# A change to a kernel

A Trainium2 kernel in raw Bass. Each change is traced through the code before it is run; then its result is given, and at the end why.

## The inputs

From the reference program:

~~~python
kernel_name = 'mk_seq_postln_d2_jaxref_r8_f1d74d'
~~~

The reference program's inputs, by name, type and shape:

~~~text
L0_attn_hidden_states: float32 [2, 2048, 128]
L0_attn_conv_w: float32 [128, 4]
L0_attn_Wq: float32 [128, 64]
L0_attn_Wk: float32 [128, 64]
L0_attn_Wv: float32 [128, 128]
L0_attn_Wb: float32 [128, 4]
L0_attn_Wg: float32 [128, 128]
L0_attn_norm_w: float32 [32]
L0_attn_Wo: float32 [128, 128]
L0_ffn_gate_w: float32 [128, 8]
L0_ffn_w1: float32 [8, 128, 512]
L0_ffn_b1: float32 [8, 512]
L0_ffn_w2: float32 [8, 512, 128]
L0_ffn_b2: float32 [8, 128]
L1_attn_wq_w: float32 [128, 128]
L1_attn_wq_b: float32 [128]
L1_attn_wk_w: float32 [128, 128]
L1_attn_wk_b: float32 [128]
L1_attn_wv_w: float32 [128, 128]
L1_attn_wv_b: float32 [128]
L1_attn_wo_w: float32 [128, 128]
L1_attn_wo_b: float32 [128]
L1_ffn_Wr: float32 [128, 8]
L1_ffn_br: float32 [8]
L1_ffn_W1: float32 [8, 128, 256]
L1_ffn_W3: float32 [8, 128, 256]
L1_ffn_W2: float32 [8, 256, 128]
~~~

## The kernel

This version passes the check below. Parts that the changes do not touch are left out, as marked.

~~~python
from contextlib import ExitStack
import concourse.bass as bass
from concourse import mybir
F32 = mybir.dt.float32
U32 = mybir.dt.uint32
I32 = mybir.dt.int32
ALU = mybir.AluOpType
ACT = mybir.ActivationFunctionType
AX = mybir.AxisListType
P = 128
B, L, D = 2, 2048, 128
BLOCKS = B * L // P
PER = BLOCKS // B
H, DK, DV = 4, 16, 32
QK = H * DK
CH = 32
SUB = 16
NC = P // CH
KC = 3
WID = 2 * QK + 2 * D + H
RW = DV + DK
E = 8
# ... lines 23 to 26 left out
def take(nc, name):
    TAKEN.append(nc.alloc_semaphore(name))
    return TAKEN[-1]
# ... lines 30 to 41 left out
LW = D + E + 1
GROUPS = B * PER // 4
QKW = 2 * QK
MAGIC = 1597463007.0
def blocks_of(g):
    n = (g % B) * PER + 4 * (g // B)
    return slice(n, n + 4)
def steps_of(t, g):
    return t[:, 4 * (g // B):4 * (g // B) + 4, g % B]
def span_of(g):
    at = (g % B) * L + (g // B) * 512
    return slice(at, at + 512)
NEWTON = 12
def newton(pool, y, t, x, done, base):
    for i in range(0, NEWTON, 4):
        if i:
            pool.wait_ge(done, base + i)
        pool.tensor_tensor(t, y, y, ALU.mult).then_inc(done, 1)
        pool.wait_ge(done, base + i + 1)
        pool.tensor_tensor(t, t, x, ALU.mult).then_inc(done, 1)
        pool.wait_ge(done, base + i + 2)
        pool.tensor_scalar(t, t, -0.5, 1.5, ALU.mult, ALU.add).then_inc(done, 1)
        pool.wait_ge(done, base + i + 3)
        pool.tensor_tensor(y, y, t, ALU.mult).then_inc(done, 1)
def stage_project(nc, io, sb):
    with ExitStack() as st:
        def tmp(name, shp):
            return st.enter_context(nc.sbuf_tensor(name, shp, F32))
        def sem(name):
            return take(nc, name)
        def bank(name, shp):
# ... lines 73 to 79 stand in the diff
        n2, rn, nt = (tmp(n, [P, 4 * 2 * H]) for n in ("n2", "rn", "nt"))
        kqr = [tmp(f"kqr{i}", [P, 4, QKW]) for i in range(2)]
        kqn = [tmp(f"kqn{i}", [P, 4, 2, H, CH]) for i in range(2)]
        th, beta = tmp("th", [P, 4, H]), tmp("beta", [P, 4, H])
        ga, gb = tmp("ga", [P, 4, H, SUB]), tmp("gb", [P, 4, H, SUB])
        a16 = [tmp(f"a16_{i}", [P, 4, H, SUB]) for i in range(2)]
        cau4, sub8, cau = tmp("cau4", [P, NC, CH]), tmp("sub8", [P, NC, 2]), tmp("cau", [P, CH])
        psX, psV, psG, psE = bank("psX", [P, 4, P]), bank("psV", [P, 4, D]), bank("psG", [P, 512]), bank("psE", [P, 2, 2, P])
# ... lines 88 to 98 stand in the diff
        def kq_of(g):
            return psP[:, :, 0:2 * (QKW + H)].rearrange("p a (j c) -> p a j c", j=2)
        with nc.Block(no_gpsimd_drain=True) as block:
            @block.sync
            def _(sp):
                for g in range(2):
                    sp.dma_start(x[:, blocks_of(g)], x_dram[:, g % B, g // B]).then_inc(x_in[g], 16)
                sp.dma_start(cw[:, :], io["L0_conv_w"][:, :]).then_inc(cw_in, 16)
                for n, c in (("L0_Wk", 0), ("L0_Wq", QK), ("L0_Wb", QKW), ("L0_Wv", QKW + H), ("L0_Wg", QKW + H + D)):
# ... lines 108 to 118 stand in the diff
                def keep_where(ap, base, pattern, mult, op=ALU.is_ge, fill=0.0):
                    nonlocal made
                    pool.wait_ge(const, made)
                    pool.affine_select(out=ap, in_=ap, compare_op=op, fill=fill, base=base, pattern=pattern,
                                       channel_multiplier=mult).then_inc(const, 1)
                    made += 1
                pool.memset(ident[:, :], 0.0).then_inc(const, 1)
                pool.memset(cau4[:, :, :], 1.0).then_inc(const, 1)
                pool.memset(sub8[:, :, :], 1.0).then_inc(const, 1)
                pool.memset(ones_h[:, :], 1.0 / DV).then_inc(const, 1)
                pool.memset(xT[:, :, 0:KC], 0.0).then_inc(const, 1)
                for i in range(2):
                    pool.memset(kqn[i][:, :, :, :, :], 0.0).then_inc(const, 1)
                made = 7
                keep_where(ident[:, :], 0, [[-1, P]], 1, ALU.not_equal, 1.0)
                keep_where(cau4[:, :, :], 0, [[-CH, NC], [0, CH]], 1)
                keep_where(cau4[:, :, :], 0, [[CH, NC], [1, CH]], -1)
                keep_where(sub8[:, :, :], 0, [[-CH, NC], [-SUB, 2]], 1)
                keep_where(sub8[:, :, :], SUB - 1, [[CH, NC], [SUB, 2]], -1)
                keep_where(ones_h[:, :], 0, [[-DV, H]], 1)
                keep_where(ones_h[:, :], DV - 1, [[DV, H]], -1)
                def scale_rows(g):
                    s = blocks_of(g)
                    pool.wait_ge(g_sb, 2 * g + 2)
                    pool.tensor_tensor(ga[:, :, :, :], steps_of(gk, g)[:, :, :, 0:SUB], spread(mb[:, s, :, 0], SUB), ALU.mult).then_inc(a_step, 1)
                    pool.tensor_tensor(gb[:, :, :, :], steps_of(gk, g)[:, :, :, SUB:CH], spread(mb[:, s, :, 1], SUB), ALU.mult).then_inc(a_step, 1)
                    if g >= 2:
                        pool.wait_ge(stored[g % 2], 16 * (g // 2))
                    pool.wait_ge(a_step, 2 * g + 2)
                    pool.tensor_tensor(a16[g % 2][:, :, :, :], ga[:, :, :, :], gb[:, :, :, :], ALU.add).then_inc(a_done, 1)
                    pool.wait_ge(a_done, g + 1)
                for g in range(GROUPS + 2):
                    if g < GROUPS:
# ... lines 152 to 159 stand in the diff
                                           spread(beta[:, :, :].rearrange("p n h -> p (n h)"), 2),
                                           mask_s[:, :].unsqueeze(1).broadcast_to([P, 4 * H, 2]), ALU.mult).then_inc(b_step, 1)
                        pool.wait_ge(b_step, 2 * g + 2)
                    if 1 <= g <= GROUPS:
                        pool.wait_ge(normed, g)
                        pool.tensor_copy(steps_of(vk, g - 1)[:, :, :, DV:RW], kqn[(g - 1) % 2][:, :, 0, :, 0:DK]).then_inc(k_copied, 1)
                    if g >= 2:
                        scale_rows(g - 2)
            @block.tensor
            def _(pe):
                def x_up(g):
                    pe.wait_ge(x_in[g], 16)
                    if g:
                        pe.wait_ge(xT_sb, g)
                    for k in range(4):
                        mm = nc.tensor.transpose(psX[:, k], x[:, blocks_of(g)][:, k], ident[:, :])
                    mm.then_inc(xT_ps, 1)
                def project(g):
                    pe.wait_ge(h_done, g + 1)
                    if g:
                        pe.wait_ge(raw, g)
                        pe.wait_ge(tanhed, g)
                        pe.wait_ge(v_done, g)
                    h = hT[g % 2]
                    for k in range(4):
                        c = (k % 2) * (QKW + H)
                        nc.tensor.matmul(psP[:, k // 2, c:c + QKW + H], h[:, k * P:(k + 1) * P], wall[:, 0:QKW + H],
                                         start=True, stop=True)
                        mm = nc.tensor.matmul(psV[:, k], h[:, k * P:(k + 1) * P], wall[:, QKW + H:QKW + H + D],
                                              start=True, stop=True)
                    mm.then_inc(proj, 1)
                    if g:
                        pe.wait_ge(gate_done, g)
                    nc.tensor.matmul(psG[:, :], wall[:, QKW + H + D:WID], h[:, :], start=True, stop=True).then_inc(gate_ps, 1)
                def kq_up(g, half):
                    pe.wait_ge(normed, g + 1)
                    if 2 * g + half:
                        pe.wait_ge(kq_sb, 2 * g + half)
                    for k in range(2):
                        for a in range(2):
                            mm = nc.tensor.transpose(psE[:, k, a], kqn[g % 2][:, 2 * half + k, a].rearrange("p h c -> p (h c)"), ident[:, :])
                    mm.then_inc(kq_ps, 1)
                def scores(g, pair):
# ... lines 203 to 206 left out
                    for k in range(4):
                        n = blocks_of(g).start + k
                        for c in range(NC):
                            for i in range(2):
                                rows = slice((2 * pair + i) * CH, (2 * pair + i) * CH + DK)
                                mm = nc.tensor.matmul(psF[c * CH:(c + 1) * CH, i, k * 2 * CH:(k + 1) * 2 * CH],
                                                      kqT[rows, n, 0, c * CH:(c + 1) * CH], kqT[rows, n, :, c * CH:(c + 1) * CH],
                                                      start=True, stop=True)
                    mm.then_inc(f_ps, 1)
                pe.wait_ge(const, 14)
                x_up(0)
# ... lines 218 to 227 stand in the diff
                        scores(g - 2, 0)
                    if 1 <= g <= GROUPS:
                        kq_up(g - 1, 1)
                    if g >= 2:
                        scores(g - 2, 1)
            @block.scalar
            def _(act):
                def copy_x(g):
                    act.wait_ge(xT_ps, g + 1)
                    act.activation(xT[:, g % B, KC + 512 * (g // B):KC + 512 * (g // B + 1)], psX[:, :, :].rearrange("p k l -> p (k l)"),
                                   ACT.Copy).then_inc(xT_sb, 1)
                def copy_kq(g, half):
                    act.wait_ge(kq_ps, 2 * g + half + 1)
                    n = blocks_of(g).start + 2 * half
                    act.activation(kqT[:, n:n + 2], psE[:, :, :, :], ACT.Copy).then_inc(kq_sb, 1)
                def copy_scores(g, pair):
# ... lines 244 to 260 stand in the diff
                            act.wait_ge(sums, g)
                        act.activation(sq[:, :, :].rearrange("p (a j) c -> p a j c", a=2), kq_of(g)[:, :, :, 0:QKW], ACT.Square).then_inc(squared, 1)
                        if g >= 2:
                            act.wait_ge(normed, g - 1)
                        act.activation(kqr[g % 2][:, :, :].rearrange("p (a j) c -> p a j c", a=2), kq_of(g)[:, :, :, 0:QKW], ACT.Copy).then_inc(raw, 1)
                        if g:
# ... lines 267 to 294 stand in the diff
                    dve.wait_ge(squared, g + 1)
                    nc.vector.tensor_reduce(n2[:, :], sq[:, :, :].rearrange("p n (h c) -> p (n h) c", c=DK), AX.X, ALU.add).then_inc(sums, 1)
                    dve.wait_ge(sums, g + 1)
# ... lines 298 to 308 stand in the diff
                        .then_inc(normed, 1)
                def mask_scores(g, pair):
                    dve.wait_ge(g_sb, 2 * g + pair + 1)
                    for i in range(2):
                        ins = nc.vector.tensor_tensor(steps_of(kq, g)[:, :, 2 * pair + i, DK:RW], psF[:, i, 0:4 * 2 * CH].rearrange("p (k a l) -> p k a l", k=4, a=2)[:, :, 1],
                                                      cau[:, :].unsqueeze(1).broadcast_to([P, 4, CH]), ALU.mult)
                    ins.then_inc(m_sb, 1)
                dve.wait_ge(const, 14)
                nc.vector.tensor_reduce(cau[:, :], cau4[:, :, :].rearrange("p c l -> p l c"), AX.X, ALU.add).then_inc(masks, 1)
                nc.vector.tensor_reduce(mask_s[:, :], sub8[:, :, :].rearrange("p c l -> p l c"), AX.X, ALU.add).then_inc(masks, 1)
                nc.vector.tensor_reduce(eye[:, :], ident[:, :].rearrange("p (c l) -> p l c", c=NC), AX.X, ALU.add).then_inc(masks, 1)
                dve.wait_ge(masks, 3)
# ... lines 321 to 334 stand in the diff
    sp.dma_start(sb["tinv"][:, n], io["t_dram"].rearrange("(n p) c -> p n c", p=P)[:, n]).then_inc(sb["back"][t % 4], 16)
def stage_invert(nc, io, sb):
    SU = CH // SUB
    with ExitStack() as st:
        def tmp(name, shp):
# ... lines 340 to 369 stand in the diff
                sp.wait_ge(stored, 16)
                inverse_in(sp, io, sb, 0)
# ... lines 372 to 436 stand in the diff
                for m in range(SUB - 1):
                    rows, cols = SUB - 1 - m, m + 1
                    shape = [P, SU * H, rows, cols]
                    pr = prod[:, 0:SU * H * rows * cols].rearrange("p (g i j) -> p g i j", g=SU * H, i=rows)
                    if m:
                        dve.wait_ge(step, 2 * m)
                    nc.vector.tensor_tensor(pr, a_view[:, :, m + 1:, m:m + 1].broadcast_to(shape),
                                            t_view[:, :, m:m + 1, 0:cols].broadcast_to(shape), ALU.mult).then_inc(step, 1)
                    dve.wait_ge(step, 2 * m + 1)
                    nc.vector.tensor_tensor(t_view[:, :, m + 1:, 0:cols], t_view[:, :, m + 1:, 0:cols], pr, ALU.subtract).then_inc(step, 1)
                dve.wait_ge(step, 2 * (SUB - 1))
                nc.vector.tensor_copy(TT[:, 1], T[:, 1].rearrange("p h i j -> p j h i")).then_inc(turned, 1)
def stage_delta(nc, io, sb):
    with ExitStack() as st:
        def tmp(name, shp):
            return st.enter_context(nc.sbuf_tensor(name, shp, F32))
        def sem(name):
            return take(nc, name)
        def bank(name, shp):
            return st.enter_context(nc.psum_tensor(name, shp, F32))
        vk, kq, kqT, gk, mb, tinv, oT = (sb[n] for n in ("vk", "kq", "kqT", "gk", "mb", "tinv", "oT"))
        mask_s, eye = sb["mask_s"], sb["eye"]
        vk_now, kq_now, gk_now = tmp("vk_now", [P, B * H, RW]), tmp("kq_now", [P, B * H, RW]), tmp("gk_now", [P, B * H, CH])
        tb = [tmp(f"tb{i}", [P, B, H, 2, SUB]) for i in range(2)]
        y0, zz, uw = (tmp(n, [P, B * H * RW + CH]) for n in ("y0", "zz", "uw"))
        on = [tmp(f"on{i}", [P, NC, B, 2 * CH]) for i in range(2)]
        mt, qe = tmp("mt", [P, NC, B, CH]), tmp("qe", [P, B, NC, CH])
        S = tmp("S", [P, NC, B, DV])
        psY, psZ = bank("d_psY", [P, B * H, RW]), bank("d_psZ", [P, B * H, RW])
        psC, psS, psO = bank("d_psC", [P, NC, 512]), bank("d_psS", [P, B, DV]), bank("d_psO", [P, B, P])
        vk_in, kq_in, gk_in, y_ps, y_sb, z_ps, z_sb, w_ps, uw_done, c_ps, on_done, mt_done, qe_done, s_ps, s_sb, o_ps, o_done, const = (
            sem(n) for n in ("vk_in", "kq_in", "gk_in", "y_ps", "y_sb", "z_ps", "z_sb", "w_ps", "uw_done", "c_ps", "on_done",
                             "mt_done", "qe_done", "s_ps", "s_sb", "o_ps", "o_done", "d_const"))
        passed = sem("passed")
        expanded = [sem(f"expanded{i}") for i in range(2)]
# ... lines 472 to 478 left out
        with nc.Block(no_gpsimd_drain=True) as block:
            @block.sync
            def _(sp):
                for t in range(STEPS):
# ... lines 483 to 491 left out
                    sp.dma_start(kq_now[:, :, :].rearrange("p h c -> p (h c)"), kq[:, min(max(t - 1, 0), PER - 1)].rearrange("p b h c -> p (b h c)")).then_inc(kq_in, 16)
# ... lines 493 to 518 left out
            def _(pe):
# ... lines 520 to 544 left out
                def per_chunk(t, b):
# ... lines 546 to 552 left out
                    for h in range(H):
                        bh, at = b * H + h, (b * H + h) * RW
# ... lines 555 to 565 left out
                def scan(t, c):
                    pe.wait_ge(s_sb, NC * t + c + 1)
# ... lines 568 to 594 left out
            def _(act):
                act.sem_inc(on_done, LEAD)
                for t in range(STEPS):
                    if t < PER:
                        act.wait_ge(y_ps, t + 1)
                        act.wait_ge(uw_done, t + 1)
                        act.activation(wide(y0), psY[:, :, :], ACT.Copy).then_inc(y_sb, 1)
                        act.wait_ge(z_ps, t + 1)
                        act.activation(wide(zz), psZ[:, :, :], ACT.Copy, scale=mask_s[:, 1:2]).then_inc(z_sb, 1)
# ... lines 604 to 608 left out
                    if 1 <= t <= PER:
                        act.wait_ge(c_ps, t + 1)
                        if t >= 3:
                            act.wait_ge(s_sb, NC * t + 1)
# ... lines 613 to 660 left out
def stage_finish(nc, io, sb, w, v, router, w_in, v_in, router_in):
    with ExitStack() as st:
        def tmp(name, shp):
            return st.enter_context(nc.sbuf_tensor(f"f_{name}", shp, F32))
        def sem(name):
            return take(nc, f"f_{name}")
        def bank(name, shp):
            return st.enter_context(nc.psum_tensor(f"f_{name}", shp, F32))
        oT, gateT, r, ident, ones_h, wY, xe, logits = (sb[n] for n in ("oT", "gateT", "r", "ident", "ones_h", "wY", "xe", "logits"))
# ... lines 670 to 683 left out
        with nc.Block(no_gpsimd_drain=True) as block:
# ... lines 685 to 713 left out
            def _(act):
# ... lines 715 to 718 left out
                def root(g):
# ... lines 720 to 782 left out
            def _(dve):
# ... lines 784 to 787 left out
                def scale(g):
# ... lines 789 to 823 left out
GR = (B * L + PAIRS * (HALF - 1)) // P + 1
ROUND = float(3 * 2 ** 22)
def newton_dve(dve, y, t, x, done, base):
    for i in range(0, 9, 3):
        if i:
            dve.wait_ge(done, base + i)
        dve.tensor_tensor(t, y, y, ALU.mult).then_inc(done, 1)
        dve.wait_ge(done, base + i + 1)
        dve.scalar_tensor_tensor(t, t, -0.5, x, ALU.mult, ALU.mult).then_inc(done, 1)
        dve.wait_ge(done, base + i + 2)
        dve.scalar_tensor_tensor(y, t, 1.5, y, ALU.add, ALU.mult).then_inc(done, 1)
    dve.wait_ge(done, base + 9)
TILES = (B * L + E * (P - 1)) // P
def single_experts(nc, io, sb, tag, st, banks, w_in, wa, wb, b2):
    F = io["L0_ffn_w1"].shape[2]
    NF = F // P
    PACK = 8
    WORDS = -(-TILES // PACK)
    NB = 4
    ROWS, DEEP = 8, 4
    LAST = len(range(0, TILES, NB)) - 1
    batches = [range(i, min(i + NB, TILES)) for i in range(0, TILES, NB)]
    def tmp(name, shp, dt=F32):
        return st.enter_context(nc.sbuf_tensor(f"{tag}_{name}", shp, dt))
    def sem(name):
        return take(nc, f"{tag}_{name}")
    lg, xe, ident = sb["logits"], sb["xe"], sb["ident"]
# ... lines 851 to 853 left out
    before, ones = tmp("before", [P, P], F16), tmp("ones", [P, P], F16)
# ... lines 855 to 866 left out
    xT = [tmp(f"xT{i}", [D, P]) for i in range(2)]
    up_w = [tmp(f"up_w{i}", [D, F]) for i in range(DEEP)]
    hT = [tmp(f"hT{i}", [P, NF, P]) for i in range(DEEP)]
# ... lines 870 to 872 left out
    ve, rs, nt, shift = (tmp(n, [P, TILES]) for n in ("ve", "rs", "nt", "shift"))
    psH = [banks[i][:, :].rearrange("p (f l) -> p f l", f=NF) for i in range(2)]
    psY, psX, psR, psC = banks[2:4], banks[4], banks[5], banks[6]
    const, step, exped, weighed, selected, counted, upto_done, placed, hot, found, decoded, numbered, packed, read, stored = (sem(n) for n in (
# ... lines 877 to 880 left out
    x_ps, x_sb, h_ps, h_done, y_ps, z_done, statted, root, shifted, n_done = (sem(n) for n in (
# ... lines 882 to 886 left out
    def expert(eng, g):
        at = eng.value_load(words[0:1, g // PACK:g // PACK + 1], min_val=0, max_val=2 ** 24 - 1) if g % PACK == 0 else expert.word[eng]
# ... lines 889 to 1003 left out
    def scalar(act, ready):
# ... lines 1005 to 1009 left out
        def copy_x(g):
            act.wait_ge(x_ps, g + 1)
            if g >= 2:
                act.wait_ge(h_ps, g - 1)
            act.activation(xT[g % 2][:, :], psX[:, 0:P], ACT.Copy).then_inc(x_sb, 1)
# ... lines 1015 to 1028 left out
        normed = 0
# ... lines 1030 to 1138 left out
HALF_T = P // 2
ITEMS = BLOCKS // 2
def linear_attention(nc, io, sb, tag, st, banks, router):
    NH, DH = 16, 8
    G, R = 4, 4
# ... lines 1144 to 1146 left out
    def tmp(name, shp):
        return st.enter_context(nc.sbuf_tensor(f"{tag}_{name}", shp, F32))
    def sem(name):
        return take(nc, f"{tag}_{name}")
    xe, ident, logits = sb["xe"], sb["ident"], sb["logits"]
    r = sb["spare"][:, 0:BLOCKS * LW].rearrange("p (n c) -> p n c", c=LW)
    w_raw, wT = tmp("w_raw", [D, 4, D]), tmp("wT", [D, 3, D])
    wY, w9, c9 = tmp("wY", [D, LW]), tmp("w9", [D, E + 1]), tmp("c9", [P, E + 1])
    centre, bo_col, bo_mat = tmp("centre", [P, P]), tmp("bo_col", [P, 1]), tmp("bo_mat", [P, P])
# ... lines 1156 to 1160 left out
    xT, qT, kT, qm = tmp("xT", [D, 2 * P]), tmp("qT", [D, 2 * P]), tmp("kT", [D, 2 * P]), tmp("qm", [D, R, 2 * P])
    kv, vm = tmp("kv", [P, 2, 2, D]), tmp("vm", [P, 2, R * VS])
    S, fresh, carry_in, sc, oT = tmp("S", [P, 5, 32]), tmp("fresh", [P, 5, 32]), tmp("carry", [P, 32]), tmp("sc", [P, G, 2, R, HALF_T]), tmp("oT", [D, 2, 2, HALF_T])
    xb = [tmp(f"xb{i}", [P, 2, LW]) for i in range(2)]
    junk, xs = tmp("junk", [P, 4, D]), tmp("xs", [P, 2, D])
    ssq, ve, rstd, nt, shift = (tmp(n, [P, BLOCKS]) for n in ("ssq", "ve", "rstd", "nt", "shift"))
# ... lines 1167 to 1169 left out
    const, w_in, b_in, w_ps, w_sb, cen, nine_ps, nine, masked = (sem(n) for n in (
        "const", "w_in", "b_in", "w_ps", "w_sb", "cen", "nine_ps", "nine", "masked"))
    xs_in, t_ps, xT_sb, q_ps, qm_sb, q_sb, i_ps, kv_ps, kv_sb, vm_sb, s_ps, sc_sb, p_ps, p_sb, o_ps, o_sb, y_ps, xb_sb, r_sb, nine_sb, squared = (
        sem(n) for n in ("xs_in", "t_ps", "xT_sb", "q_ps", "qm_sb", "q_sb", "i_ps", "kv_ps", "kv_sb", "vm_sb", "s_ps", "sc_sb", "p_ps", "p_sb",
                         "o_ps", "o_sb", "y_ps", "xb_sb", "r_sb", "nine_sb", "squared"))
    step, root, shifted, z_done, sown = (sem(n) for n in ("step", "root", "shifted", "z_done", "sown"))
# ... lines 1176 to 1185 left out
        for to, n in ((bq, "wq"), (bk, "wk"), (bo_col, "wo")):
            sp.dma_start(to[:, :], io[f"L1_{n}_b"].rearrange("(e a) -> e a", a=1)).then_inc(b_in, 16)
        for to, n in ((b_kv[:, 0], "wk"), (b_kv[:, 1], "wv"), (b_o[:, :], "wo")):
# ... lines 1189 to 1207 left out
        for ap, base, pattern, mult in ((heads[:, :, :], 0, [[-R * DH, G], [-DH, R]], 1), (tri[:, :], 0, [[1, HALF_T]], -1),
                                        (tri_b[:, :], HALF_T, [[1, HALF_T]], -1), (low[:, :], -HALF_T, [[0, 1]], 1)):
# ... lines 1210 to 1284 left out
    def tensor(pe):
        def turn(n, first=False):
            if first:
                pe.wait_ge(first_in, 32)
            else:
                pe.wait_ge(xs_in, n * 32)
            for k in range(2):
                mm = nc.tensor.transpose(psA[:, k * P:(k + 1) * P], xs[:, k], ident[:, :])
            mm.then_inc(t_ps, 1)
# ... lines 1294 to 1303 left out
        def scores(n):
            pe.wait_ge(qm_sb, n + 1)
            pe.sem_inc(passed, 1)
            for k in range(2):
                for j in range(2):
                    at = slice(k * P + j * HALF_T, k * P + j * HALF_T + HALF_T)
# ... lines 1310 to 1332 left out
        def carried(n):
# ... lines 1334 to 1336 left out
            for k in range(2):
                for j in range(2):
                    at = slice(k * P + j * HALF_T, k * P + j * HALF_T + HALF_T)
# ... lines 1340 to 1380 left out
    def scalar(act):
        def copy_x(n):
            act.wait_ge(t_ps, n + 1)
            act.activation(xT[:, :], psA[:, 0:2 * P], ACT.Copy).then_inc(xT_sb, 1)
# ... lines 1385 to 1502 left out
def stage_middle(nc, io, sb, w_in, router, wa, wb, b2):
    with ExitStack() as st:
        banks = [st.enter_context(nc.psum_tensor(f"mid_ps{i}", [P, 512], F32)) for i in range(8)]
        sb["slot"] = st.enter_context(nc.sbuf_tensor("mid_slot", [P, BLOCKS], U32))
# ... lines 1507 to 1530 left out
def stage_pairs(nc, io, sb, tag, v_in, wac, wb):
    F = io["L1_ffn_W1"].shape[2]
    NF = F // P
    WORDS = -(-2 * GR // 4)
    NB = 4
    ROWS, BACK, DEEP = 8, 12, 4
    batches = [range(i, min(i + NB, GR)) for i in range(0, GR, NB)]
    with ExitStack() as st:
        def tmp(name, shp, dt=F32):
            return st.enter_context(nc.sbuf_tensor(f"{tag}_{name}", shp, dt))
        def sem(name):
            return take(nc, f"{tag}_{name}")
        def bank(name, shp):
            return st.enter_context(nc.psum_tensor(f"{tag}_{name}", shp, F32))
        lg, xe, ident = sb["logits"], sb["xe"], sb["ident"]
# ... lines 1546 to 1554 left out
        before, ones = tmp("before", [P, P], F16), tmp("ones", [P, P], F16)
# ... lines 1556 to 1569 left out
        xT = [tmp(f"xT{i}", [D, P]) for i in range(2)]
        pre, h, hT = ([tmp(f"{n}{i}", [P, 2, F]) for i in range(2)] for n in ("pre", "h", "hT"))
# ... lines 1572 to 1575 left out
        ve, rs, nt, shift = (tmp(n, [P, GR]) for n in ("ve", "rs", "nt", "shift"))
        psH = [bank(f"psH{i}", [P, 2, 512]) for i in range(2)]
        psX, psT, psY, psR = bank("psX", [P, 512]), bank("psT", [P, 2 * NF, P]), bank("psY", [P, 2, D]), bank("psR", [P, 512])
        const, b_in, step, exped, recip, w_step, weighed, selected, counted, upto_done, placed = (sem(n) for n in (
            "const", "b_in", "step", "exped", "recip", "w_step", "weighed", "selected", "counted", "upto_done", "placed"))
        hot, found, decoded, paired, packed, read, stored, bias_in = (sem(n) for n in (
# ... lines 1582 to 1584 left out
        x_ps, x_sb, h_ps, silu, h_done, t_ps, t_sb, y_ps, z_step, z_done, root, shifted, n_done, sent = (sem(n) for n in (
# ... lines 1586 to 1591 left out
        def experts(eng, g):
            at = eng.value_load(words[0:1, g // 2:g // 2 + 1], min_val=0, max_val=2 ** 24 - 1) if g % 2 == 0 else experts.word[eng]
# ... lines 1594 to 1599 left out
        with nc.Block(no_gpsimd_drain=True) as block:
# ... lines 1601 to 1674 left out
            def _(pe):
# ... lines 1676 to 1711 left out
                def turn(g):
                    pe.wait_ge(h_done, g + 1)
                    if g:
                        pe.wait_ge(t_sb, g)
                    for j in range(2):
                        for k in range(NF):
                            mm = nc.tensor.transpose(psT[:, j * NF + k], h[g % 2][:, j, k * P:(k + 1) * P], ident[:, :])
                    mm.then_inc(t_ps, 1)
# ... lines 1720 to 1748 left out
            def _(act):
                act.wait_ge(exped, 1)
                act.activation(ex[:, :], gap[:, :], ACT.Exp).then_inc(exped, 1)
                def fetch(g):
# ... lines 1753 to 1755 left out
                    act.activation(up_w[g % 2][1][:, :], wac[:, bass.ds(who[1][1], 1)].rearrange("p a f -> p (a f)"), ACT.Copy).then_inc(up_in[1], 1)
                def copy_x(g):
                    act.wait_ge(x_ps, g + 1)
                    if g >= 2:
                        act.wait_ge(h_ps, g - 1)
                    act.activation(xT[g % 2][:, :], psX[:, 0:P], ACT.Copy).then_inc(x_sb, 1)
                def gate(g):
                    act.wait_ge(h_ps, g + 1)
                    if g >= 2:
                        act.wait_ge(h_done, g - 1)
                    act.activation(pre[g % 2][:, :, :], psH[g % 2][:, :, 0:F], ACT.Silu).then_inc(silu, 1)
                def copy_h(g):
# ... lines 1768 to 1770 left out
                    act.activation(hT[g % 2][:, :, :].rearrange("p j (k l) -> p (j k) l", k=NF), psT[:, :, :], ACT.Copy).then_inc(t_sb, 1)
                def normalise(m):
                    act.wait_ge(shifted, m + 1)
                    for g in batches[m]:
                        act.activation(z[:, g], z[:, g], ACT.Identity, scale=rs[:, g:g + 1], bias=shift[:, g:g + 1]).then_inc(n_done, 1)
# ... lines 1776 to 1796 left out
            def _(dve):
                v = nc.vector
                links = 0
                def link(ins):
                    nonlocal links
                    links += 1
                    ins.then_inc(step, 1)
                    dve.wait_ge(step, links)
# ... lines 1805 to 1867 left out
                def multiply(g):
# ... lines 1869 to 1871 left out
                    v.tensor_tensor(h[g % 2][:, :, :], pre[g % 2][:, :, :], psH[g % 2][:, :, F:2 * F], ALU.mult).then_inc(h_done, 1)
# ... lines 1873 to 1905 left out
_INS = ["L0_attn_hidden_states", "L0_attn_conv_w", "L0_attn_Wq", "L0_attn_Wk", "L0_attn_Wv", "L0_attn_Wb", "L0_attn_Wg",
        "L0_attn_norm_w", "L0_attn_Wo", "L0_ffn_gate_w", "L0_ffn_w1", "L0_ffn_b1", "L0_ffn_w2", "L0_ffn_b2",
        "L1_attn_wq_w", "L1_attn_wq_b", "L1_attn_wk_w", "L1_attn_wk_b", "L1_attn_wv_w", "L1_attn_wv_b",
        "L1_attn_wo_w", "L1_attn_wo_b", "L1_ffn_Wr", "L1_ffn_br", "L1_ffn_W1", "L1_ffn_W3", "L1_ffn_W2"]
def build(nc, io):
    TAKEN.clear()
    io["a_dram"] = nc.dram_tensor("a_dram", [B * L, H * SUB], F32, kind="Internal").ap()
    io["t_dram"] = nc.dram_tensor("t_dram", [B * L, H * SUB], F32, kind="Internal").ap()
    with ExitStack() as ctx:
        def keep(name, shp):
            return ctx.enter_context(nc.sbuf_tensor(name, shp, F32))
        sb = {"ident": keep("ident", [P, P]), "r": keep("r", [P, BLOCKS, LW]), "wY": keep("wY0", [H * DV, LW])}
# ... lines 1918 to 1931 stand in the diff
            stage_delta(nc, io, sb)
        F0, F1 = io["L0_ffn_w1"].shape[2], io["L1_ffn_W1"].shape[2]
        w = {"wa": keep("wa", [D, E, F0]), "wb": keep("wb", [P, E * (F0 // P), D]), "b2": keep("b2", [P, E, D])}
        v = {"wac": keep("wac", [D, E, 2 * F1]), "wb": keep("vb", [P, E * (F1 // P), D])}
        router = keep("router", [D, E])
        w_in, v_in, router_in = (take(nc, n) for n in ("m_w_in", "m_v_in", "router_in"))
        sb["xe"], sb["logits"] = keep("xe", [P, BLOCKS, XW]), keep("logits", [P, BLOCKS, E])
# ... lines 1939 to 1943 left out
def kernel(**inputs):
# ... lines 1945 to 1948 left out
    arrays, io = {}, {}
    for name in _INS:
# ... lines 1951 to 1953 left out
        io[short] = nc.dram_tensor(f"in_{name}", a.shape, mybir.dt.from_np(a.dtype), kind="ExternalInput").ap()
    io["out"] = nc.dram_tensor("out_0", (B, L, D), F32, kind="ExternalOutput").ap()
# ... lines 1956 to 1958 left out
~~~

## The check

Each version is built for the chip and then run in the instruction-level simulator with its race detector on. The run must end, and the outputs must be finite and agree with the reference within bounds. A version can fail by a data race, a semaphore race, a deadlock, NaN or inf, wrong values, a read of memory that it has not written, or a refusal by the build. The simulator fills memory that was never written with NaN and refuses most reads of bytes that still belong to an earlier tile.

## Change 1, to the kernel above

~~~diff
--- before.py
+++ after.py
@@ -73,7 +73,7 @@
             return st.enter_context(nc.psum_tensor(name, shp, F32))
         x, vk, kq, kqT, gk, gateT, mb, ident = (sb[n] for n in ("x0", "vk", "kq", "kqT", "gk", "gateT", "mb", "ident"))
         mask_s, eye, ones_h = sb["mask_s"], sb["eye"], sb["ones_h"]
-        xT = tmp("xT", [D, B, KC + L])
+        xT, A, wo, nw, wr, a_in, o_in = (sb[n] for n in ("xT", "i_A", "wo", "nw", "wr", "a_in", "o_in"))
         conv, hT = [tmp(f"conv{i}", [D, 512]) for i in range(2)], [tmp(f"hT{i}", [D, 512]) for i in range(2)]
         wall, cw = tmp("wall", [D, WID]), tmp("cw", [D, KC + 1])
         sq = tmp("sq", [P, 4, QKW])
@@ -88,11 +88,11 @@
         psP, psF = bank("psP", [P, 2, 512]), bank("psF", [P, 2, 512])
         x_in, w_in, cw_in = [sem(f"x_in{g}") for g in range(GROUPS)], sem("w_in"), sem("cw_in")
         const, masks = sem("p_const"), sem("p_masks")
-        xT_ps, xT_sb, taps, conv_done, h_done = (sem(n) for n in ("xT_ps", "xT_sb", "taps", "conv_done", "h_done"))
+        xT_ps, xT_sb, taps, conv_done, h_done, tapped = (sem(n) for n in ("xT_ps", "xT_sb", "taps", "conv_done", "h_done", "tapped"))
         proj, gate_ps, gate_done, squared, tanhed, v_done = (sem(n) for n in ("proj", "gate_ps", "gate_done", "squared", "tanhed", "v_done"))
         sums, guess, root, normed, n_step = (sem(n) for n in ("sums", "guess", "root", "normed", "n_step"))
         raw, kq_ps, kq_sb, f_ps, g_sb, m_sb = (sem(n) for n in ("raw", "kq_ps", "kq_sb", "f_ps", "g_sb", "m_sb"))
-        b_step, a_step, a_done, k_copied = (sem(n) for n in ("b_step", "a_step", "a_done", "k_copied"))
+        b_step, a_step, a_done, k_copied, k_saved = (sem(n) for n in ("b_step", "a_step", "a_done", "k_copied", "k_saved"))
         stored = [sem(f"p_stored{i}") for i in range(2)]
         x_dram = io["x"].rearrange("b (t k p) d -> p b t k d", p=P, k=4)
         a_dram = io["a_dram"].rearrange("(n p) c -> p n c", p=P)
@@ -108,11 +108,17 @@
                     sp.dma_start(wall[:, c:c + io[n].shape[1]], io[n][:, :]).then_inc(w_in, 16)
                 for g in range(2, GROUPS):
                     sp.dma_start(x[:, blocks_of(g)], x_dram[:, g % B, g // B]).then_inc(x_in[g], 16)
+                sp.dma_start(wo[:, :], io["L0_Wo"][:, :]).then_inc(o_in, 16)
+                for h in range(H):
+                    sp.dma_start(nw[h * DV:(h + 1) * DV, :], io["L0_norm_w"].rearrange("(n a) -> n a", a=1)).then_inc(o_in, 16)
+                sp.dma_start(wr[:, :], io["L0_ffn_gate_w"][:, :]).then_inc(o_in, 16)
                 for g in range(GROUPS):
+                    n = blocks_of(g)
                     sp.wait_ge(a_done, g + 1)
-                    sp.dma_start(a_dram[:, blocks_of(g)], a16[g % 2][:, :, :, :].rearrange("p n h c -> p n (h c)")).then_inc(stored[g % 2], 16)
-                for i in range(2):
-                    sp.wait_ge(stored[i], 16 * GROUPS // 2)
+                    sp.dma_start(a_dram[:, n], a16[g % 2][:, :, :, :].rearrange("p n h c -> p n (h c)")).then_inc(stored[g % 2], 16)
+                    sp.wait_ge(stored[g % 2], 16 * (g // 2 + 1))
+                    sp.dma_start(A[n.start * NC:n.stop * NC, :, :, :, :].rearrange("p s i h j -> p (s i h j)"),
+                                 io["a_dram"].rearrange("(p i) c -> p (i c)", i=CH)[n.start * NC:n.stop * NC]).then_inc(a_in, 16)
             @block.gpsimd
             def _(pool):
                 made = 0
@@ -152,8 +158,6 @@
                         s = blocks_of(g)
                         pool.wait_ge(tanhed, g + 1)
                         pool.tensor_scalar(beta[:, :, :], th[:, :, :], 0.5, 0.5, ALU.mult, ALU.add).then_inc(b_step, 1)
-                        pool.wait_ge(guess, g + 1)
-                        newton(pool, rn[:, :], nt[:, :], n2[:, :], root, NEWTON * g)
                         pool.wait_ge(masks, 3)
                         pool.wait_ge(b_step, 2 * g + 1)
                         pool.tensor_tensor(mb[:, s, :, :].rearrange("p n h s -> p (n h) s"),
@@ -218,10 +222,10 @@
                 x_up(1)
                 pe.wait_ge(w_in, 16 * 5)
                 for g in range(GROUPS + 2):
+                    if g < GROUPS:
+                        project(g)
                     if g + 2 < GROUPS:
                         x_up(g + 2)
-                    if g < GROUPS:
-                        project(g)
                     if 1 <= g <= GROUPS:
                         kq_up(g - 1, 0)
                     if g >= 2:
@@ -244,17 +248,23 @@
                     act.wait_ge(f_ps, 2 * g + pair + 1)
                     act.activation(steps_of(gk, g)[:, :, 2 * pair:2 * pair + 2], psF[:, :, 0:4 * 2 * CH].rearrange("p i (k a l) -> p k i a l", k=4, a=2)[:, :, :, 0],
                                    ACT.Copy).then_inc(g_sb, 1)
+                def silu_h(g):
+                    act.wait_ge(conv_done, g + 1)
+                    if g >= 2:
+                        act.wait_ge(gate_ps, g - 1)
+                    act.activation(hT[g % 2][:, :], conv[g % 2][:, :], ACT.Silu).then_inc(h_done, 1)
+                def first_tap(g):
+                    act.wait_ge(xT_sb, g + 1)
+                    if g >= 2:
+                        act.wait_ge(h_done, g - 1)
+                    act.activation(conv[g % 2][:, :], xT[:, g % B, 512 * (g // B):512 * (g // B) + 512], ACT.Copy, scale=cw[:, 0:1]).then_inc(tapped, 1)
                 copy_x(0)
+                act.wait_ge(cw_in, 16)
+                first_tap(0)
                 copy_x(1)
+                first_tap(1)
+                silu_h(0)
                 for g in range(GROUPS + 2):
-                    s = blocks_of(g)
-                    if g < GROUPS:
-                        act.wait_ge(conv_done, g + 1)
-                        if g >= 2:
-                            act.wait_ge(gate_ps, g - 1)
-                        act.activation(hT[g % 2][:, :], conv[g % 2][:, :], ACT.Silu).then_inc(h_done, 1)
-                    if g + 2 < GROUPS:
-                        copy_x(g + 2)
                     if g < GROUPS:
                         act.wait_ge(proj, g + 1)
                         if g:
@@ -267,28 +277,32 @@
                             act.wait_ge(b_step, 2 * g - 1)
                         act.activation(th[:, :, :].rearrange("p (a j) h -> p a j h", a=2), kq_of(g)[:, :, :, QKW:QKW + H], ACT.Tanh, scale=0.5).then_inc(tanhed, 1)
                         act.activation(steps_of(vk, g)[:, :, :, 0:DV], psV[:, :, :].rearrange("p n (h c) -> p n h c", h=H), ACT.Copy).then_inc(v_done, 1)
+                    if 1 <= g <= GROUPS:
+                        copy_kq(g - 1, 0)
+                    if g < GROUPS:
                         act.wait_ge(gate_ps, g + 1)
                         act.activation(gateT[:, span_of(g)], psG[:, :], ACT.Silu).then_inc(gate_done, 1)
-                    if 1 <= g <= GROUPS:
-                        act.wait_ge(normed, g)
-                        act.activation(steps_of(kq, g - 1)[:, :, :, 0:DK], kqn[(g - 1) % 2][:, :, 0, :, 0:DK], ACT.Copy).then_inc(k_copied, 1)
-                        copy_kq(g - 1, 0)
+                    if g + 2 < GROUPS:
+                        copy_x(g + 2)
+                    if g + 1 < GROUPS:
+                        silu_h(g + 1)
                     if g >= 2:
                         copy_scores(g - 2, 0)
                     if 1 <= g <= GROUPS:
                         copy_kq(g - 1, 1)
+                        act.activation(steps_of(kq, g - 1)[:, :, :, 0:DK], kqn[(g - 1) % 2][:, :, 0, :, 0:DK], ACT.Copy).then_inc(k_saved, 1)
+                    if g + 2 < GROUPS:
+                        first_tap(g + 2)
                     if g >= 2:
                         copy_scores(g - 2, 1)
             @block.vector
             def _(dve):
                 def convolve(g):
                     out, b, at = conv[g % 2][:, :], g % B, 512 * (g // B)
-                    dve.wait_ge(xT_sb, g + 1)
-                    if g >= 2:
-                        dve.wait_ge(h_done, g - 1)
-                    nc.vector.tensor_scalar(out, xT[:, b, at:at + 512], cw[:, 0:1], None, ALU.mult).then_inc(taps, 1)
+                    dve.wait_ge(tapped, g + 1)
                     for i in range(1, KC + 1):
-                        dve.wait_ge(taps, KC * g + i)
+                        if i > 1:
+                            dve.wait_ge(taps, (KC - 1) * g + i - 1)
                         nc.vector.scalar_tensor_tensor(out, xT[:, b, at + i:at + i + 512], cw[:, i:i + 1], out, ALU.mult, ALU.add)\
                             .then_inc(taps if i < KC else conv_done, 1)
                 def normalise(g):
@@ -298,11 +312,13 @@
                     nc.vector.tensor_scalar(n2[:, :], n2[:, :], 1e-24, None, ALU.max).then_inc(n_step, 1)
                     dve.wait_ge(n_step, g + 1)
                     nc.vector.tensor_scalar(rn[:, :].bitcast(I32), n2[:, :].bitcast(I32), -0.5, MAGIC, ALU.mult, ALU.add).then_inc(guess, 1)
+                    dve.wait_ge(guess, g + 1)
+                    newton_dve(dve, rn[:, :], nt[:, :], n2[:, :], root, 9 * g)
                 def scale_kq(g):
-                    dve.wait_ge(root, NEWTON * g + NEWTON)
                     if g >= 2:
                         dve.wait_ge(kq_ps, 2 * g - 2)
-                        dve.wait_ge(k_copied, 2 * g - 2)
+                        dve.wait_ge(k_copied, g - 1)
+                        dve.wait_ge(k_saved, g - 1)
                     dve.wait_ge(raw, g + 1)
                     nc.vector.tensor_tensor(kqn[g % 2][:, :, :, :, 0:DK].rearrange("p n a h c -> p (n a h) c"),
                                             kqr[g % 2][:, :, :].rearrange("p n (h c) -> p (n h) c", c=DK), spread(rn[:, :], DK), ALU.mult)\
@@ -321,14 +337,15 @@
                 dve.wait_ge(cw_in, 16)
                 convolve(0)
                 for g in range(GROUPS + 2):
-                    if 1 <= g <= GROUPS:
-                        scale_kq(g - 1)
                     if g + 1 < GROUPS:
                         convolve(g + 1)
                     if g < GROUPS:
                         normalise(g)
                     if g >= 2:
                         mask_scores(g - 2, 0)
+                    if g < GROUPS:
+                        scale_kq(g)
+                    if g >= 2:
                         mask_scores(g - 2, 1)
 def inverse_in(sp, io, sb, t):
     n = slice(t, t + PER + 1, PER)
@@ -340,30 +357,22 @@
             return st.enter_context(nc.sbuf_tensor(name, shp, F32))
         def sem(name):
             return take(nc, name)
-        A, T, TT = tmp("i_A", [P, SU, SUB, H, SUB]), tmp("i_T", [P, SU, H, SUB, SUB]), tmp("i_TT", [P, SU, SUB, H, SUB])
+        A, (T, TT) = sb["i_A"], (tmp("i_T", [P, SU, H, SUB, SUB]), tmp("i_TT", [P, SU, SUB, H, SUB]))
         A2 = tmp("i_A2", [P, SU, H, SUB, SUB])
         prod = tmp("i_prod", [P, SU * H * 64])
         a_turned = sem("a_turned")
-        a_in, t_set, step, turned, stored = (sem(n) for n in ("a_in", "t_set", "i_step", "turned", "i_stored"))
+        a_in, o_in = sb["a_in"], sb["o_in"]
+        t_set, step, turned, stored = (sem(n) for n in ("t_set", "i_step", "turned", "i_stored"))
         sb["back"] = [sem(f"i_back{i}") for i in range(4)]
-        r, ident, wY = sb["r"], sb["ident"], sb["wY"]
-        wo, nw, wr, centre = tmp("i_wo", [H * DV, D]), tmp("i_nw", [P, 1]), tmp("i_wr", [D, E]), tmp("i_centre", [P, P])
-        w9, wnT, xT = tmp("i_w9", [D, E + 1]), tmp("i_wnT", [D, H * DV]), [tmp(f"i_xT{i}", [D, 512]) for i in range(2)]
+        r, ident, wY, xT, wo, nw, wr = (sb[n] for n in ("r", "ident", "wY", "xT", "wo", "nw", "wr"))
+        centre, w9, wnT = tmp("i_centre", [P, P]), tmp("i_w9", [D, E + 1]), tmp("i_wnT", [D, H * DV])
         psA, psB, psC, psN = (st.enter_context(nc.psum_tensor(f"i_ps{n}", [P, 512], F32)) for n in "ABCN")
-        psX = [st.enter_context(nc.psum_tensor(f"i_psX{i}", [P, 4, P], F32)) for i in range(2)]
-        o_in, cen, nine_ps, w9_sb, wn_sb, wt_ps, wt_sb, x_ps, x_sb, n_ps = (sem(f"i_{n}") for n in (
-            "o_in", "cen", "nine_ps", "w9_sb", "wn_sb", "wt_ps", "wt_sb", "x_ps", "x_sb", "n_ps"))
+        cen, nine_ps, w9_sb, wn_sb, wt_ps, wt_sb, n_ps = (sem(f"i_{n}") for n in ("cen", "nine_ps", "w9_sb", "wn_sb", "wt_ps", "wt_sb", "n_ps"))
         a_view, t_view = (t[:, :, :, :, :].rearrange("p s h i j -> p (s h) i j") for t in (A2, T))
         by_head = [A[:, s].rearrange("p i h j -> p h i j") for s in range(SU)]
         with nc.Block(no_gpsimd_drain=True) as block:
             @block.sync
             def _(sp):
-                sp.dma_start(A[:, :, :, :, :].rearrange("p s i h j -> p (s i h j)"), io["a_dram"].rearrange("(p i) c -> p (i c)", i=CH)).then_inc(a_in, 16)
-                sp.dma_start(wo[:, :], io["L0_Wo"][:, :]).then_inc(o_in, 16)
-                for h in range(H):
-                    sp.dma_start(nw[h * DV:(h + 1) * DV, :], io["L0_norm_w"].rearrange("(n a) -> n a", a=1)).then_inc(o_in, 16)
-                sp.dma_start(wr[:, :], io["L0_ffn_gate_w"][:, :]).then_inc(o_in, 16)
-                sp.wait_ge(o_in, 16 * (H + 2))
                 t_out = io["t_dram"].rearrange("(p s j) c -> p s (j c)", s=SU, j=SUB)
                 sp.wait_ge(turned, SU)
                 sp.dma_start(t_out, TT[:, :, :, :, :].rearrange("p s j h i -> p s (j h i)")).then_inc(stored, 16)
@@ -372,65 +381,44 @@
                 inverse_in(sp, io, sb, 1)
             @block.gpsimd
             def _(pool):
+                pool.memset(w9[:, E:E + 1], -1.0 / D)
+                pool.tensor_scalar(centre[:, :], ident[:, :], -1.0 / D, None, ALU.add).then_inc(cen, 1)
                 pool.memset(T[:, :, :, :, :], 0.0).then_inc(t_set, 1)
                 pool.wait_ge(t_set, 1)
                 pool.memset(T[:, :, :, :, :].rearrange("p s h i j -> p (s h) (i j)")[:, :, 0:SUB * SUB:SUB + 1], 1.0).then_inc(t_set, 1)
-                pool.memset(w9[:, E:E + 1], -1.0 / D)
-                pool.tensor_scalar(centre[:, :], ident[:, :], -1.0 / D, None, ALU.add).then_inc(cen, 1)
             @block.tensor
             def _(pe):
-                def turn(g):
-                    if g >= 2:
-                        pe.wait_ge(x_sb, g - 1)
-                    for k in range(4):
-                        mm = nc.tensor.transpose(psX[g % 2][:, k], r[:, 4 * g + k, 0:D], ident[:, :])
-                    mm.then_inc(x_ps, 1)
                 pe.wait_ge(cen, 1)
                 pe.wait_ge(o_in, 16 * (H + 2))
                 nc.tensor.matmul(psA[:, 0:E], centre[:, :], wr[:, :], start=True, stop=True).then_inc(nine_ps, 1)
                 pe.wait_ge(wn_sb, 1)
                 nc.tensor.transpose(psB[:, 0:P], wY[:, 0:D], ident[:, :]).then_inc(wt_ps, 1)
-                turn(0)
-                turn(1)
                 pe.wait_ge(w9_sb, 1)
                 pe.wait_ge(wt_sb, 1)
                 nc.tensor.matmul(psC[:, 0:E + 1], wnT[:, :], w9[:, :], start=True, stop=True).then_inc(nine_ps, 1)
-                for g in range(GROUPS):
-                    pe.wait_ge(x_sb, g + 1)
-                    for k in range(4):
-                        at = (4 * g + k) * (E + 1)
-                        mm = nc.tensor.matmul(psN[:, at:at + E + 1], xT[g % 2][:, k * P:(k + 1) * P], w9[:, :], start=True, stop=True)
-                    mm.then_inc(n_ps, 1)
-                    if g + 2 < GROUPS:
-                        turn(g + 2)
+                for n in range(BLOCKS):
+                    mm = nc.tensor.matmul(psN[:, n * (E + 1):(n + 1) * (E + 1)], xT[:, n // PER, KC + n % PER * P:KC + n % PER * P + P], w9[:, :],
+                                          start=True, stop=True)
+                mm.then_inc(n_ps, 1)
             @block.scalar
             def _(act):
-                act.wait_ge(a_in, 16)
-                act.activation(A2[:, 0], by_head[0], ACT.Copy).then_inc(a_turned, 1)
                 act.wait_ge(o_in, 16 * (H + 2))
                 act.activation(wY[:, 0:D], wo[:, :], ACT.Copy, scale=nw[:, 0:1]).then_inc(wn_sb, 1)
                 act.wait_ge(nine_ps, 1)
                 act.activation(w9[:, 0:E], psA[:, 0:E], ACT.Copy).then_inc(w9_sb, 1)
                 act.wait_ge(wt_ps, 1)
                 act.activation(wnT[:, :], psB[:, 0:P], ACT.Copy).then_inc(wt_sb, 1)
-                def copy_x(g):
-                    act.wait_ge(x_ps, g + 1)
-                    if g >= 2:
-                        act.wait_ge(n_ps, g - 1)
-                    act.activation(xT[g % 2][:, :], psX[g % 2][:, :, :].rearrange("p k l -> p (k l)"), ACT.Copy).then_inc(x_sb, 1)
-                for g in range(GROUPS - 4):
-                    copy_x(g)
+                act.wait_ge(a_in, 16 * GROUPS)
+                act.activation(A2[:, 0], by_head[0], ACT.Copy).then_inc(a_turned, 1)
+                act.wait_ge(nine_ps, 2)
+                act.activation(wY[:, D:LW], psC[:, 0:E + 1], ACT.Copy)
+                act.wait_ge(n_ps, 1)
+                act.activation(r[:, :, D:LW], psN[:, 0:BLOCKS * (E + 1)].rearrange("p (n c) -> p n c", c=E + 1), ACT.Copy)
                 act.wait_ge(step, 2 * (SUB - 1))
                 act.activation(TT[:, 0], T[:, 0].rearrange("p h i j -> p j h i"), ACT.Copy).then_inc(turned, 1)
-                for g in range(GROUPS - 4, GROUPS):
-                    copy_x(g)
-                act.wait_ge(nine_ps, 2)
-                act.activation(wY[:, D:LW], psC[:, 0:E + 1], ACT.Copy)
-                act.wait_ge(n_ps, GROUPS)
-                act.activation(r[:, :, D:LW], psN[:, 0:BLOCKS * (E + 1)].rearrange("p (n c) -> p n c", c=E + 1), ACT.Copy)
             @block.vector
             def _(dve):
-                dve.wait_ge(a_in, 16)
+                dve.wait_ge(a_in, 16 * GROUPS)
                 nc.vector.tensor_copy(A2[:, 1], by_head[1]).then_inc(a_turned, 1)
                 dve.wait_ge(a_turned, SU)
                 dve.wait_ge(t_set, 2)
@@ -1918,14 +1906,17 @@
         sb["x0"] = sb["r"][:, :, 0:D]
         io["outs0"] = nc.dram_tensor("outs0_dram", [TILES * P, D], F32, kind="Internal").ap()
         io["xe_dram"] = nc.dram_tensor("xe_dram", [B * L, XW], F32, kind="Internal").ap()
-        sb["spare"], sb["ones_h"] = keep("spare", [P, 2 * B * L]), keep("ones_h", [P, H])
-        sb["oT"], sb["gateT"] = sb["spare"][:, 0:B * L].rearrange("p (b l) -> p b l", b=B), sb["spare"][:, B * L:2 * B * L]
+        sb["spare"], sb["ones_h"] = keep("spare", [P, B * (KC + L) + B + B * L]), keep("ones_h", [P, H])
+        sb["oT"], sb["gateT"] = sb["spare"][:, 0:B * L].rearrange("p (b l) -> p b l", b=B), sb["spare"][:, B * (KC + L) + B:]
+        sb["xT"] = sb["spare"][:, 0:B * (KC + L)].rearrange("p (b l) -> p b l", b=B)
         with ExitStack() as steps:
             def step(name, shp):
                 return steps.enter_context(nc.sbuf_tensor(name, shp, F32))
             sb["vk"], sb["kq"], sb["gk"] = step("vk", [P, PER, B, H, RW]), step("kq", [P, PER, B, H, RW]), step("gk", [P, PER, B, H, CH])
             sb["kqT"], sb["mb"] = step("kqT", [P, BLOCKS, 2, P]), step("mb", [P, BLOCKS, H, 2])
             sb["mask_s"], sb["eye"] = step("mask_s", [P, 2]), step("eye", [P, CH])
+            sb["i_A"], sb["a_in"] = step("i_A", [P, CH // SUB, SUB, H, SUB]), take(nc, "a_in")
+            sb["wo"], sb["nw"], sb["wr"], sb["o_in"] = step("i_wo", [H * DV, D]), step("i_nw", [P, 1]), step("i_wr", [D, E]), take(nc, "i_o_in")
             stage_project(nc, io, sb)
             sb["tinv"] = step("tinv", [P, BLOCKS, H * SUB])
             stage_invert(nc, io, sb)
~~~

### Trace

1. The hunks in order:
 - Project locals: `xT` becomes a view of `spare`; `A, wo, nw, wr, a_in, o_in` come from `sb`.
 - New semaphores `tapped`, `k_saved`.
 - SP queue: weight loads moved here; each group's `a_dram` store is followed by a load into 16 partitions of `A`.
 - Pool: Newton and its `guess` wait removed.
 - PE: `project(g)` before `x_up(g + 2)`.
 - ScalarE: `silu_h`, `first_tap`, new order, key copy counted by `k_saved`.
 - VectorE: three taps, `newton_dve`, new waits, `scale_kq(g)` moved into trip g.
 - Invert: tiles, the turns and `psX` removed; `psN` products read `xT`; ScalarE reordered.
 - Build: `spare` 8192 to 8200 words, `i_A`, `i_wo`, `i_nw`, `i_wr` held to the end of delta.

2. Layout. B=2, L=2048, KC=3, so `xT` takes words 0 to 4101, and `gateT` starts at `B * (KC + L) + B` = 4104 and ends at 8200. No overlap. `oT` covers words 0 to 4095, on top of `xT`. Does anything write `oT` while `xT` is needed? The last `xT` readers are the `psN` matmuls in invert; ScalarE waits `n_ps` 1 inside that block, and `oT` belongs to delta, a later block. Closed.

3. Space. Persistent bytes per partition: r 17536, wY 548, ident 512, spare 32800, vk and kq 49152, gk 16384, kqT 32768, mb 1024, the new step tiles 8740, tinv 8192, small ones 152; about 167800. Invert adds T, TT, A2 24576, prod 2048 and about 1060: about 195500. Project lacks tinv and adds about 29400: about 189000. Delta's visible tiles add about 18300. The Trainium skill gives about 208 KiB usable, 212992 bytes, so all three fit with more than 5 KiB left. Semaphores: two added, `x_ps` and `x_sb` removed, `a_in` and `o_in` moved; the net is zero.

4. A loads. GROUPS=8. For g=0, n is 0:4 and partitions are 0:16; for g=1, n is 16:20 and partitions 64:80; for g=7, n is 28:32 and partitions 112:128. Partition p holds rows 32p to 32p+31, so 16 partitions hold exactly the group's 512 rows. Can the load read before the store lands? `sp.wait_ge(stored[g % 2], 16 * (g // 2 + 1))` comes between them: g=0 waits 16, g=2 waits 32, g=7 waits 64. Only one store is in flight per semaphore, so the full count means landed. Consumers wait `a_in` for `16 * GROUPS`, the total of all eight loads, on both ScalarE and VectorE. Weights: 1+4+1 loads give 96, equal to `16 * (H + 2)`, waited by PE and ScalarE before use. SP's own removed wait guarded no SP access.

5. Convolution. `first_tap(0)` reads `xT` columns 0:512, including the memset columns 0:3. Who orders that? `copy_x(0)` waits `xT_ps`, which PE raises after `pe.wait_ge(const, 14)`; then `act.wait_ge(xT_sb, 1)`. `cw` is covered by `cw_in`. VectorE waits `tapped` g+1. Taps: i=1 and i=2 raise `taps`, i=3 raises `conv_done`; waits are 2g+1 then 2g+2. g=0: 1, 2; g=7: 15, 16. Right for two increments per trip. Reuse of `conv[g % 2]`: `first_tap(g)` waits `h_done` g-1, that is silu of g-2, which itself waited on that convolution. Closed. `hT` reuse: `silu_h(g)` waits `gate_ps` g-1, after all reads by `project(g - 2)`.

6. Newton. `guess` waited at g+1, then nine increments from base 9g, with waits +1, +2, +3 and so on, ending at 9g+9. `NEWTON = 12` over steps of four is also three iterations, and t = -0.5·y²·x, y = (t+1.5)·y is the same formula. `scale_kq` loses its `root` wait; is `rn` visible? The final wait in `newton_dve` runs on VectorE before it. `normalise(g + 1)` overwrites `rn` after `scale_kq(g)` on the same queue, which the skill's PSUM page calls strict FIFO, and intermediate waits on later VectorE completions separate them. The pool no longer touches `n2`, `rn` or `nt`.

7. `kqn` reuse. `scale_kq(g)` waits `kq_ps` 2g-2, which is `kq_up(g - 2, 1)`; `k_copied` g-1 and `k_saved` g-1, one increment per group on each. g=2: 2, 1, 1, exactly group 0. The ScalarE key copy lost its `normed` wait; it follows `copy_kq(g - 1, 1)`, whose `kq_ps` wait follows PE's wait on `normed` g. Ordered. `raw` g+1 covers `kqr`, and ScalarE's rewrite waits `normed` g-1.

8. Deadlock, trip g=3 in the middle. PE: `project(3)` needs `h_done` 4, raised by `silu_h(3)` in ScalarE trip 2. That follows `copy_kq(1, 0)` and `copy_x(4)`, served by PE trip 2 (`x_up(4)`, then `kq_up(1, 0)`), and `conv_done` 4 from `convolve(3)`, first in VectorE trip 2. `convolve(3)` needs `tapped` 4, from `first_tap(3)` in ScalarE trip 1. VectorE trip 3: `convolve(4)` needs `first_tap(4)` of ScalarE trip 2; `normalise(3)` needs `squared` 4; `mask_scores(1, 0)` needs `copy_scores(1, 0)`, which comes after `silu_h(4)`, served by `convolve(4)` already issued. `scale_kq(3)` then needs `k_copied` 2 and `k_saved` 2 from trip 2. ScalarE's last item `copy_scores(1, 1)` needs PE's second score, which may wait for the first mask, already done before `scale_kq(3)`. The waits in `scores` are left out; nothing printed makes them depend on a later trip.

9. First and last trips. Trip 0: `copy_x(2)` needs `x_up(2)`, after `project(0)`, which needs `silu_h(0)` before the loop, served by `convolve(0)`. Trip 0 of VectorE starts with `convolve(1)`, served by `first_tap(1)`. Trips 8 and 9 only carry `kq_up(7, *)`, scores and masks of 6 and 7; their producers are in trip 7 or earlier on the same pattern.

10. Invert. `psN` gets 32·9 = 288 columns, within one 512-word bank, each product start and stop on its own columns, so bit clearing loses no accumulation. Block 17 reads batch 1, columns 3+128 to 3+256: where `copy_x(1)` put it. ScalarE waits `nine_ps` 2 before `psC` and `n_ps` 1 before `psN`. Does ScalarE's earlier weight work block VectorE for ever? PE needs only `cen`, `o_in`, `wn_sb`, `w9_sb`, `wt_sb`, none from VectorE, so `a_turned` reaches 2 and `step` reaches 30. `w9`'s last column is set on Pool before the instruction that raises `cen`, as the unchanged pair order leaves it.

11. The riskiest new access is the read of `xT` by three engines in two stages; `tapped` in project and the end of the block close it. The remaining doubt is in left-out waits. No fault was found; a pass is the forecast.

Verdict before the run: it passes the check (chance of passing: 88 in 100).

### Result

The version passed the check. It also gave the right result on a Trainium2 chip.

## Why change 1 passed

A near version failed with a semaphore race:

~~~text
SemaphoreRace: DVE (I-1386) waits for semaphore $140 k_copied >= 2, which can be met by Pool (I-142) (incremented it to 1) and also by Activation (I-1129) (incremented it to 4): on hardware the wait may pass after either.
~~~

From that version to this one:

~~~diff
--- before.py
+++ after.py
@@ -93,5 +93,5 @@
         sums, guess, root, normed, n_step = (sem(n) for n in ("sums", "guess", "root", "normed", "n_step"))
         raw, kq_ps, kq_sb, f_ps, g_sb, m_sb = (sem(n) for n in ("raw", "kq_ps", "kq_sb", "f_ps", "g_sb", "m_sb"))
-        b_step, a_step, a_done, k_copied = (sem(n) for n in ("b_step", "a_step", "a_done", "k_copied"))
+        b_step, a_step, a_done, k_copied, k_saved = (sem(n) for n in ("b_step", "a_step", "a_done", "k_copied", "k_saved"))
         stored = [sem(f"p_stored{i}") for i in range(2)]
         x_dram = io["x"].rearrange("b (t k p) d -> p b t k d", p=P, k=4)
@@ -291,5 +291,5 @@
                     if 1 <= g <= GROUPS:
                         copy_kq(g - 1, 1)
-                        act.activation(steps_of(kq, g - 1)[:, :, :, 0:DK], kqn[(g - 1) % 2][:, :, 0, :, 0:DK], ACT.Copy).then_inc(k_copied, 1)
+                        act.activation(steps_of(kq, g - 1)[:, :, :, 0:DK], kqn[(g - 1) % 2][:, :, 0, :, 0:DK], ACT.Copy).then_inc(k_saved, 1)
                     if g + 2 < GROUPS:
                         first_tap(g + 2)
@@ -318,5 +318,6 @@
                     if g >= 2:
                         dve.wait_ge(kq_ps, 2 * g - 2)
-                        dve.wait_ge(k_copied, 2 * g - 2)
+                        dve.wait_ge(k_copied, g - 1)
+                        dve.wait_ge(k_saved, g - 1)
                     dve.wait_ge(raw, g + 1)
                     nc.vector.tensor_tensor(kqn[g % 2][:, :, :, :, 0:DK].rearrange("p n a h c -> p (n a h) c"),
~~~

The easiest break is reuse of `kqn[g % 2]`. `scale_kq(g)` overwrites what two engines copy for group g-2: Pool into `vk` (`k_copied`) and ScalarE into `kq` (`k_saved`). VectorE waits `k_copied` at g-1 and `k_saved` at g-1. At g=2 each must reach 1, so each engine's group 0 copy is done.

In the near version both copies increment `k_copied`, and the wait is `2 * g - 2`, which is 2 at g=2. ScalarE's copies of groups 0 and 1 could make 2 while Pool still reads group 0. The message names `k_copied >= 2`, with Pool I-142 and Activation I-1129 as increments that can meet it. I-142 raised the count to 1, so it is Pool's first increment of `k_copied`, its group 0 copy. The stale overwrite is not run. The rule, from the message, is that a wait on a count raised by two engines must not be able to pass without an increment that it stands for, unless another wait orders that increment; `a_turned` has two engines too, but its 2 needs both.

The passing kernel shared `k_copied` too. There `dve.wait_ge(root, NEWTON * g + NEWTON)` put Pool's `newton` of group g, issued after its copy of group g-2, before the write. `squared` did the same for ScalarE, whose Square of group g is issued after its copy of group g-2. The change drops the `root` wait, so the split counts carry Pool's order. For g=7 both reach 6, groups 0 to 5.

The trace in hindsight. Step 7 decided it: "`k_copied` g-1 and `k_saved` g-1, one increment per group on each" is the line the near version lacks. The step did not say that the removed `root` wait had ordered the Pool copy, so it closed the risk without naming what had been lost.

Step 9 is false in "their producers are in trip 7 or earlier": PE issues `kq_up(7, 0)` and `scores(6, 0)` in trip 8 and `scores(7, 0)` in trip 9; ScalarE's `copy_kq(7, 0)` is in trip 8. Its "only carry" is false too: trip 8 also has both key copies of group 7, and Pool runs `scale_rows` of 6 and 7 in trips 8 and 9. The no-deadlock conclusion stands.

Step 8 rested on left-out waits in `scores`, and said so. The result settles that doubt, and that the kernel fits and builds.

To carry over. When a change moves a per-engine ordering wait away from a buffer's reuse, check whether the remaining semaphore counts increments from two engines; where its wait can pass without one of those it stands for, give each reader its own count, as `k_copied` and `k_saved` do here.
